# A change to a kernel

A Trainium2 kernel in raw Bass. Each change is traced through the code before it is run; then its result is given, and at the end why.

## The inputs

From the reference program:

~~~python
kernel_name = 'mk_cond_seq_d2_seqx_r8_58cd03'
~~~

The reference program's inputs, by name, type and shape:

~~~text
x: float32 [2, 512, 128]
cond_1024: float32 [2, 128]
L0_cond_ln1_g: float32 [128]
L0_cond_ln1_b: float32 [128]
L0_cond_ln2_g: float32 [128]
L0_cond_ln2_b: float32 [128]
L0_cond_ada_w: float32 [128, 768]
L0_cond_ada_b: float32 [768]
L0_cond_grid_wq: float32 [128, 128]
L0_cond_grid_wk: float32 [128, 128]
L0_cond_grid_wv: float32 [128, 128]
L0_cond_grid_wo: float32 [128, 128]
L0_cond_reg_wq: float32 [128, 128]
L0_cond_reg_wk: float32 [128, 128]
L0_cond_reg_wv: float32 [128, 128]
L0_cond_reg_wo: float32 [128, 128]
L0_cond_ent_wq: float32 [128, 128]
L0_cond_ent_wk: float32 [128, 128]
L0_cond_ent_wv: float32 [128, 128]
L0_cond_ent_wo: float32 [128, 128]
L0_cond_sem_wq: float32 [128, 128]
L0_cond_sem_wk: float32 [128, 128]
L0_cond_sem_wv: float32 [128, 128]
L0_cond_sem_wo: float32 [128, 128]
L0_cond_fus_wg: float32 [512, 4]
L0_cond_fus_bg: float32 [4]
L0_cond_fus_wo: float32 [128, 128]
L0_cond_ffn_w1: float32 [128, 512]
L0_cond_ffn_w2: float32 [512, 128]
L0_cond_ffn_w3: float32 [128, 512]
L1_cond_norm_g: float32 [128]
L1_cond_norm_b: float32 [128]
L1_cond_Wq: float32 [128, 128]
L1_cond_bq: float32 [128]
L1_cond_Wk: float32 [128, 128]
L1_cond_bk: float32 [128]
L1_cond_Wv: float32 [128, 128]
L1_cond_bv: float32 [128]
L1_cond_emb_W: float32 [128, 256]
L1_cond_emb_b: float32 [256]
L1_cond_sn_g: float32 [128]
L1_cond_sn_b: float32 [128]
L1_cond_out_W: float32 [128, 128]
L1_cond_out_b: float32 [128]
~~~

## The kernel

This version passes the check below. Parts that the changes do not touch are left out, as marked.

~~~python
from contextlib import ExitStack
import concourse.bass as bass
from concourse import mybir
F32 = mybir.dt.float32
BF16 = mybir.dt.bfloat16
ALU = mybir.AluOpType
ACT = mybir.ActivationFunctionType
AX = mybir.AxisListType
P = 128
B, S, D = 2, 512, 128
T = B * S
NT = T // P
QT = S // P
H, DH = 16, 8
G = 4
NG = H // G
# ... lines 17 to 25 left out
STEPS = 2 * B * NG
VW = 32
WARM = 20
LOOPED = STEPS // 4 - 1
C_GAIN, C_BIAS, C_NG, C_NB, C_BK, C_COND, C_ADA, C_END = 0, 3, 6, 7, 8, 9, 11, 17
A_W, A_GW, A_ID, A_HM, A_LM, A_END = 17, 17 + 768, 17 + 1024, 17 + 1152, 17 + 1280, 17 + 1304
R_G, R_BQ, R_BV, R_OB, R_COND, R_FB, R_END = 0, 256, 384, 512, 640, 896, 900
W_WO, W_FWO, W_FWG, W_W1, W_W3, W_W2, W_QV, W_K, W_OUT, W_END = (
    0, 512, 640, 656, 1168, 1680, 2192, 2448, 2576, 2704)
def program(nc, x, pk_a, pk_b, pk_c, rows, cst_bf, stk_c, stk_o, out):
    ctx = ExitStack()
    with ctx:
# ... lines 38 to 41 left out
        qk_dram = [[nc.dram_tensor(f"qk_{t}{s}", [B * NG, G, DH, TERMS, S], BF16).ap() for s in "kq"] for t in "gs"]
        x_sb = sb("x_sb", [P, NT, D])
# ... lines 44 to 46 left out
        rw = sb("rw", [P, R_END])
# ... lines 48 to 51 left out
        vc = sb("vc", [P, 2, B * NG, QT, G * DH])
        vb = sb("vb", [P, 4, QT, G, VW])
        prod = sb("prod", [P, 5 * NT * D])
        parts_mem = sb("parts", [P, 4, 3, B, S], BF16)
        kv = sb("kv", [P, 5, 2, NT, D])
        ql = sb("ql", [P, 2, NT, D])
        o_sb = sb("o_sb", [P, 2, QT, B * NG + 1, G * DH])
        oev = sb("oev", [P, S])
# ... lines 60 to 71 left out
        ga = sb("ga", [P, 3, B])
        ba = sb("ba", [P, 3, B])
        gr = sb("gr", [P, B, 2 * D])
        ls = sb("ls", [P, 5 * NT * H])
        lsm = sb("lsm", [P, 2, NT * H])
        wop = sb("wop", [P, B, 4, D + 4])
# ... lines 78 to 83 left out
        o_loc = pv[:, 1:4:2]
        woT_sb = oev[:, :].rearrange("p (i c) -> p i c", i=4)
        ident = pa[:, A_ID:A_ID + P]
# ... lines 87 to 89 left out
        oT_sb = kvf[:, 0:2048].rearrange("p (n i c) -> p n i c", n=QT, i=4)
        xh = kvf[:, 2048:3072].rearrange("p (t d) -> p t d", t=NT)
        nT = kvf[:, 3072:4096].rearrange("p (b s) -> p b s", b=B)
# ... lines 93 to 96 left out
        ctx_sb = kvf[:, 8192:8448].rearrange("p (b d) -> p b d", b=B)
        kx = kvf[:, 8448:9472].rearrange("p (b s) -> p b s", b=B)
        u_sb = a_buf.rearrange("p n g s -> p (n g s)").rearrange("p (f b s) -> p f b s", f=FT, b=B)
        kt_sb = prod[:, 0:1024].rearrange("p (t d) -> p t d", t=NT)
        qT_sb = prod[:, 1024:2048].rearrange("p (b s) -> p b s", b=B)
        hT = prod[:, 2048:3072].rearrange("p (b s) -> p b s", b=B)
# ... lines 103 to 115 stand in the diff
            return ps[:, i, :]
        names = """warm_in warmed x0_in x1_in pa_in wqk_in wb_in wo_in wc_in rw_in cst_in grid0_out sem0_out grid1_out sem1_out kv_moved out_done
          dve_chain act_chain gp_chain tanh_c siluT silb_ready ada_mm gr_mm ga_ready gr_ready var1 rstd1 xh1_ready xT1
# ... lines 119 to 125 stand in the diff
        sm = {n: sem(n) for n in names}
        load_done = [sem(f"load_done{u}") for u in range(4)]
        v_done = [sem(f"v_done{u}") for u in range(4)]
        m_done = [sem(f"m_done{u}") for u in range(4)]
        def chainer(eng, s):
            count = [0]
            def link(ins):
                count[0] += 1
                ins.then_inc(s, 1)
                eng.wait_ge(s, count[0])
            return link
# ... lines 137 to 139 left out
        def _(sp):
            xs = x.rearrange("b (t p) d -> b p t d", p=P)
            sp.dma_start(x_sb[:, 0:QT, :], xs[0]).then_inc(sm["x0_in"], 16)
            sp.dma_start(pa[:, :], pk_a).then_inc(sm["pa_in"], 16)
            sp.dma_start(x_sb[:, QT:NT, :], xs[1]).then_inc(sm["x1_in"], 16)
            sp.dma_start(wb[:, 0:512], pk_b[:, 0:512]).then_inc(sm["wqk_in"], 16)
            sp.dma_start(rw[:, :], rows).then_inc(sm["rw_in"], 16)
# ... lines 147 to 153 left out
            def parts_out(i):
                b, n = i // 4, i % 4
                ty, side = n // 2, n % 2
                dst = qk_dram[ty][side].rearrange("(b g) h d j q -> b (g h d) j q", b=B)[b]
                runs = ((5, 1, 0), (3, 2, 0), (0, 3, 0)) if side else ((0, 3, 0), (3, 2, 1), (5, 1, 2))
                for k, (j0, c, first) in enumerate(runs):
                    sp.wait_ge(sm[f"part{k + 1}"], i + 1)
                    src = parts_mem[:, n, first:first + (c if side else 1), b, :]
                    sp.dma_start(dst[:, j0:j0 + c, :], src if side else src.broadcast_to([P, c, S])) \
                        .then_inc(qk_out[ty][b], 16)
            def load(u, bg):
                for side in range(2):
                    src = qk_dram[u % 2][side].rearrange("n h d j q -> n (d j) h q")
                    sp.dma_start(stk[0:DATA, u, side, :, :], src[bass.ds(bg, 1)].rearrange("o r h q -> (o r) h q")) \
# ... lines 168 to 170 left out
            def max_rows(step, u):
                sp.wait_ge(sm["mt_evac"], step + 1)
                sp.dma_start(stk[MROW:ROWS, u, 1, :, :],
                             mrow[:, u % 2, :].unsqueeze(1).broadcast_to([3 * G, G, S])).then_inc(m_done[u], 16)
            def neighbours():
                sp.wait_ge(sm["tok_act"], 3 * NT)
                for slot, to, at, edge, tile_to, tile_at in ((0, 1, 0, 0, 1, 0), (2, 0, 1, P - 1, 0, 1)):
                    far = P - 1 - edge
                    end = (NT - 1) * (edge > 0)
                    for dst, src in ((kv[to:to + P - 1, slot], kv[at:at + P - 1, 1]),
# ... lines 181 to 183 left out
                        sp.dma_start(dst, src).then_inc(sm["kv_moved"], 16)
# ... lines 185 to 198 left out
            for ty in range(2):
                sp.wait_ge(qk_out[ty][1], OUTS)
            def steps(it, last):
                for u in range(4):
                    n = 4 * it + u
                    if not (last and u == 3):
                        max_rows(n + 1, (u + 1) % 4)
                    if not last:
# ... lines 207 to 211 left out
            for b in range(B):
                sp.wait_ge(sm["o_ready"], b + 1)
                sp.dma_start(out[b].rearrange("(t p) d -> p t d", p=P), x_sb[:, QT * b:QT * (b + 1), :]) \
# ... lines 215 to 217 left out
        def _(gp):
            link = chainer(gp, sm["gp_chain"])
            link(gp.memset(mhalf[:, :], -0.5))
            def inv_std(k, eps, t0, t1, var, ready):
                gp.wait_ge(*var)
                link(gp.tensor_scalar(rstd[:, k, t0:t1], mv[:, k, t0:t1, 1], eps, None, ALU.add))
# ... lines 224 to 240 left out
            for n in range(5):
                ins = gp.tensor_tensor(pv[:, n], kv[:, n, 0], ql[:, 0 if n < 3 else 1], ALU.mult)
            link(ins)
            pg = prod[:, :].rearrange("p (g d) -> p g d", d=DH)
            link(gp.tensor_tensor(pg[:, :, 0:4], pg[:, :, 0:4], pg[:, :, 4:8], ALU.add))
            link(gp.tensor_tensor(pg[:, :, 0:2], pg[:, :, 0:2], pg[:, :, 2:4], ALU.add))
            link(gp.tensor_tensor(ls[:, :].unsqueeze(2), pg[:, :, 0:1], pg[:, :, 1:2], ALU.add))
            lr = ls[:, 0:3 * NT * H].rearrange("p (n h) -> p n h", h=H)
            gp.tensor_tensor(lr, lr, lmask.unsqueeze(2).broadcast_to([P, 3 * NT, H]), ALU.add).then_inc(sm["loc_scores"], 1)
# ... lines 250 to 254 left out
            gp.tensor_tensor(l5[:, 0:3, :], l5[:, 0:3, :], lsm[:, 0:1, :].broadcast_to([P, 3, NT * H]), ALU.subtract)
            gp.tensor_tensor(l5[:, 3:5, :], l5[:, 3:5, :], lsm[:, 1:2, :].broadcast_to([P, 2, NT * H]), ALU.subtract) \
                .then_inc(sm["loc_soft"], 1)
            gp.wait_ge(sm["loc_exp"], 1)
            link(gp.tensor_tensor(lsm[:, :, :], l5[:, 0:4:3, :], l5[:, 1:5:3, :], ALU.add))
            gp.tensor_tensor(lsm[:, 0, :], lsm[:, 0, :], l5[:, 2, :], ALU.add).then_inc(sm["loc_sum"], 1)
            for n in range(5):
                w = ls[:, n * NT * H:(n + 1) * NT * H].unsqueeze(2).broadcast_to([P, NT * H, DH])
                ins = gp.tensor_tensor(pv[:, n].rearrange("p t (h d) -> p (t h) d", d=DH),
                                       kv[:, n, 1].rearrange("p t (h d) -> p (t h) d", d=DH), w, ALU.mult)
            link(ins)
            link(gp.tensor_tensor(pv[:, 0], pv[:, 0], pv[:, 1], ALU.add))
            gp.tensor_tensor(o_loc[:, 0], pv[:, 0], pv[:, 2], ALU.add)
            link(gp.tensor_tensor(o_loc[:, 1], pv[:, 3], pv[:, 4], ALU.add))
            gp.wait_ge(sm["loc_inv"], 4)
            for a in range(2):
                o8 = o_loc[:, a].rearrange("p t (h d) -> p (t h) d", d=DH)
                ins = gp.tensor_tensor(o8, o8, lsm[:, a, :].unsqueeze(2).broadcast_to([P, NT * H, DH]), ALU.mult)
            ins.then_inc(sm["loc_out"], 1)
            gp.wait_ge(sm["rw_in"], 16)
            cond = rw[:, R_COND:R_COND + 256].rearrange("p (b d) -> p b d", b=B)
            gp.tensor_scalar(cgh, cond, 0.5, None, ALU.mult)
            link(gp.tensor_tensor(cgb, cond, rw[:, R_OB:R_OB + P].unsqueeze(1).broadcast_to([P, B, D]), ALU.mult))
            for b in range(B):
                inv_std(1, 1e-6, QT * b, QT * (b + 1), (sm["var2"], b + 1), sm["rstd2"])
            for b in range(B):
# ... lines 281 to 283 left out
                gp.tensor_tensor(xgb[:, t, :], x_sb[:, t, :], cgb[:, b:b + 1, :].broadcast_to([P, QT, D]), ALU.add) \
# ... lines 285 to 287 left out
        def max_evac(act, step, par):
            act.wait_ge(sm["mt_ready"], step + 1)
            act.activation(mrow[:, par, :], bank(7)[0:3 * G, 0:S // 2].bitcast(BF16), ACT.Copy).then_inc(sm["mt_evac"], 1)
        @block.scalar
        def _(act):
            link = chainer(act, sm["act_chain"])
            act.sem_inc(sm["st_free"], 2)
            act.wait_ge(sm["pa_in"], 16)
            act.activation(sil[:, 0, :], pa[:, C_COND:C_COND + B], ACT.Tanh, scale=0.5).then_inc(sm["tanh_c"], 1)
            act.wait_ge(sm["ga_ready"], 1)
            for b in range(B):
                act.wait_ge(sm["xT1"], b + 1)
                act.activation(nxb[:, b, :], bank(b), ACT.Identity, scale=ga[:, 0, b:b + 1],
                               bias=ba[:, 0, b:b + 1]).then_inc(sm["nx_ready"], 1)
            act.wait_ge(sm["warmed"], 1)
            for i in range(9):
                if i < 8:
                    b, n = i // 4, i % 4
                    act.wait_ge(sm["qk_mm"], i + 1)
                    act.activation(parts_mem[:, n, 0, b, :], bank(4 + n), ACT.Copy, scale=SCALE if n % 2 else 1.0) \
                        .then_inc(sm["part1"], 1)
                if i >= 1:
                    b, n = (i - 1) // 4, (i - 1) % 4
                    act.wait_ge(sm["resid1"], i)
                    act.activation(parts_mem[:, n, 1, b, :], resid[(i - 1) % 3], ACT.Copy).then_inc(sm["part2"], 1)
            for t in range(NT):
                act.wait_ge(sm["tok_mm"], t + 1)
                bk = bank(2 + t % 4)
                act.activation(ql[:, :, t, :], bk[:, 0:256].rearrange("p (a d) -> p a d", a=2), ACT.Copy, scale=SCALE) \
                    .then_inc(sm["tok_act"], 1)
                act.activation(vc[:, :, NG * (t // QT):NG * (t // QT + 1), t % QT, :],
                               bk[:, 256:512].rearrange("p (a g c) -> p a g c", a=2, g=NG), ACT.Copy) \
                    .then_inc(sm["tok_act"], 1)
                if t == 5:
                    act.wait_ge(sm["woT"], 1)
                    act.activation(woT_sb, bank(7).rearrange("p (i c) -> p i c", i=4), ACT.Copy).then_inc(sm["woT_sb"], 1)
            act.wait_ge(sm["part3"], 8)
            for j in range(NT, 3 * NT):
                act.wait_ge(sm["tok_mm"], j + 1)
                src = bank(2 + j % 4)
                if j < 2 * NT:
                    dst = kv[:, 1:4:2, :, j - NT, :]
                    act.activation(dst, src.rearrange("p (n a d) -> p n a d", n=2, a=2), ACT.Copy).then_inc(sm["tok_act"], 1)
                else:
                    act.activation(kv[:, 4, :, j - 2 * NT, :], src[:, 0:256].rearrange("p (a d) -> p a d", a=2), ACT.Copy) \
# ... lines 333 to 335 left out
            def o_evac(n):
                act.wait_ge(sm["a_free"], 4 * n + 2)
                act.wait_ge(sm["ot_ready"], n + 1)
                act.activation(oev[:, :], bank(6), ACT.Copy).then_inc(sm["o_evac"], 1)
            def steps(it, last):
                for u in range(4):
                    n = 4 * it + u
                    for kt in range(QT):
                        act.wait_ge(sm["a_free"], 4 * n + kt + 1)
                        for p in range(2):
                            act.wait_ge(sm["st_ready"], 8 * n + 2 * kt + p + 1)
                            act.activation(a_buf[:, kt % 2, 2 * p:2 * p + 2, :], ps[:, 2 + 2 * p:4 + 2 * p, :], ACT.Exp) \
                                .then_inc(sm["st_free"], 1)
                            if kt == 0 and p == 1:
# ... lines 350 to 363 stand in the diff
            with act.Fori(0, LOOPED) as it:
                steps(it, False)
            steps(LOOPED, True)
# ... lines 367 to 373 stand in the diff
                act.wait_ge(sm["h_mm"], n + 1)
                if n >= 2:
                    act.wait_ge(sm["h_v"], n - 1)
                act.activation(th[:, n % 2], bank(2 + 2 * (n % 2)), ACT.Tanh, scale=0.5).then_inc(sm["h_tanh"], 1)
            def nx3(b):
                act.wait_ge(sm["xT3"], b + 1)
                act.activation(nT[:, b, :], bank(LAST[b][0]), ACT.Identity, scale=pa[:, C_NG:C_NG + 1],
                               bias=pa[:, C_NB:C_NB + 1]).then_inc(sm["nx3"], 1)
            def k_exp(b):
                act.wait_ge(sm["k_max"], b + 1)
                act.activation(kx[:, b, :], bank(LAST[b][2]), ACT.Exp, bias=ksm[:, b, 2:3],
                               accum_out=ksm[:, b, 3:4]).then_inc(sm["k_exp"], 1)
            def q_exp(b):
                act.wait_ge(sm["q_max"], b + 1)
                qb = q_sb[:, QT * b:QT * (b + 1), :]
                act.activation(qb, qb, ACT.Exp).then_inc(sm["q_exp"], 1)
            def k_copy(b):
                act.wait_ge(sm["kt_mm"], b + 1)
                act.activation(kt_sb[:, QT * b:QT * (b + 1), :], bank(LAST[b][2]).rearrange("p (t d) -> p t d", t=QT),
                               ACT.Copy).then_inc(sm["kt_sb"], 1)
            def q_copy(b):
                act.wait_ge(sm["qT"], b + 1)
                act.activation(qT_sb[:, b, :], bank(LAST[b][0]), ACT.Copy).then_inc(sm["qT_sb"], 1)
            def h4(b):
                act.wait_ge(sm["xT4"], b + 1)
                act.activation(hT[:, b, :], bank(LAST[b][0]), ACT.Identity, scale=ga[:, 2, b:b + 1],
# ... lines 400 to 413 stand in the diff
            h_tanh(1, 0)
            h_tanh(1, 1)
            nx3(0)
            h_tanh(1, 2)
            k_exp(0)
# ... lines 419 to 430 left out
        def _(dve):
            link = chainer(dve, sm["dve_chain"])
            def stats(k, t, src):
                link(dve.bn_stats(bst[:, t, :], src))
                return dve.bn_aggr(mv[:, k, t, :], bst[:, t, :])
            def normalise(k, t, dst, src):
                return dve.tensor_scalar(dst, src, mv[:, k, t, 0:1], rstd[:, k, t:t + 1], ALU.subtract, ALU.mult)
            dve.memset(parts_mem[:, 0, 0, 0, :], 0.0).then_inc(sm["warm_in"], 1)
            for b in range(B):
                dve.wait_ge(sm[f"x{b}_in"], 16)
                for t in range(QT * b, QT * (b + 1)):
                    ins = dve.bn_stats(bst[:, t, :], x_sb[:, t, :])
                link(ins)
# ... lines 444 to 447 left out
            link(dve.scalar_tensor_tensor(sil[:, 1, :], sil[:, 0, :], 1.0, pa[:, C_COND:C_COND + B], ALU.add, ALU.mult))
            dve.tensor_scalar(sil[:, 2, :], sil[:, 1, :], 0.5, None, ALU.mult).then_inc(sm["siluT"], 1)
            dve.wait_ge(sm["siluT"], 1)
            dve.tensor_copy(silb[:, :, :], sil[:, 2, :].unsqueeze(2).broadcast_to([P, B, P])).then_inc(sm["silb_ready"], 1)
            for b in range(B):
                dve.wait_ge(sm["var1"], b + 1)
                dve.wait_ge(sm["rstd1"], b + 1)
                for t in range(QT * b, QT * (b + 1)):
                    normalise(0, t, xh1[:, t, :], x_sb[:, t, :]).then_inc(sm["xh1_ready"], 1)
            dve.wait_ge(sm["ada_mm"], 1)
            link(dve.tensor_tensor(ada[:, :, :], bank(2)[:, 0:12].rearrange("p (j b) -> p j b", b=B),
                                   pa[:, C_ADA:C_ADA + 6].unsqueeze(2).broadcast_to([P, 6, B]), ALU.add))
            sc = ada[:, 0:3, :]
            dve.scalar_tensor_tensor(ga[:, :, :], sc, 1.0,
                                     pa[:, C_GAIN:C_GAIN + 3].unsqueeze(2).broadcast_to([P, 3, B]), ALU.add, ALU.mult)
            link(dve.scalar_tensor_tensor(ba[:, :, :], sc, 1.0,
                                          pa[:, C_BIAS:C_BIAS + 3].unsqueeze(2).broadcast_to([P, 3, B]), ALU.add, ALU.mult))
            dve.tensor_tensor(ba[:, :, :], ba[:, :, :], ada[:, 3:6, :], ALU.add).then_inc(sm["ga_ready"], 1)
            dve.wait_ge(sm["gr_mm"], 1)
            dve.wait_ge(sm["rw_in"], 16)
            link(dve.tensor_tensor(gr[:, :, :], bank(3).rearrange("p (b c) -> p b c", b=B),
                                   rw[:, R_G:R_G + 256].unsqueeze(1).broadcast_to([P, B, 256]), ALU.add))
            dve.tensor_scalar(gr[:, :, D:2 * D], gr[:, :, D:2 * D], 0.5, None, ALU.mult).then_inc(sm["gr_ready"], 1)
            for i in range(9):
                if i < 8:
# ... lines 473 to 476 left out
                    dve.scalar_tensor_tensor(resid[i % 3], bank(4 + n), SCALE if n % 2 else 1.0, parts_mem[:, n, 0, b, :],
                                             ALU.mult, ALU.subtract).then_inc(sm["resid1"], 1)
                if i >= 1:
# ... lines 480 to 482 left out
                    dve.tensor_tensor(parts_mem[:, n, 2, b, :], resid[(i - 1) % 3], parts_mem[:, n, 1, b, :], ALU.subtract) \
                        .then_inc(sm["part3"], 1)
            def row_max(step, r, par):
                dve.wait_ge(sm["s_ready"], 16 * step + r + 1)
                dve.tensor_reduce(mneg[:, par, r:r + 1], bank(r % 2), AX.X, ALU.max, negate=True) \
                    .then_inc(sm["s_max"], 1)
            def split(step, par, k):
                m = mneg[:, par, :].rearrange("p (h q) -> p q h", h=G)
                r = mres[:, par, :].rearrange("p (h q) -> p q h", h=G)
                if k == 0:
                    dve.wait_ge(sm["s_max"], 16 * (step + 1))
# ... lines 494 to 497 left out
                elif k == 1:
                    dve.tensor_tensor(r, m, mprt[:, par, :, 0, :], ALU.subtract).then_inc(sm["split_step"], 1)
                elif k == 2:
                    dve.tensor_copy(mprt[:, par, :, 1, :], r).then_inc(sm["split_step"], 1)
                elif k == 3:
                    dve.tensor_tensor(r, r, mprt[:, par, :, 1, :], ALU.subtract).then_inc(sm["split_step"], 1)
                else:
                    dve.tensor_copy(mprt[:, par, :, 2, :], r).then_inc(sm["m_split"], 1)
            def o_inv(n):
                t7 = bank(7).rearrange("p (n c) -> p n c", c=VW)
                dve.wait_ge(sm["ot_ready"], n + 2)
                dve.reciprocal(orec[:, :].unsqueeze(2), t7[:, :, DH:DH + 1]).then_inc(sm["o_rec"], 1)
            def o_norm(n, ty, slot):
                t4d = bank(7).rearrange("p (q h c) -> p q h c", q=QT, c=VW)
                dve.wait_ge(sm["o_rec"], n + 1)
                dst = o_sb[:, ty, :, bass.ds(slot, 1), :].rearrange("p q o (h d) -> p q (o h) d", d=DH)
                inv = orec[:, :].rearrange("p (q h) -> p q h", q=QT).unsqueeze(3).broadcast_to([P, QT, G, DH])
                dve.tensor_tensor(dst, t4d[:, :, :, 0:DH], inv, ALU.mult).then_inc(sm["o_norm"], 1)
            def fold():
                dve.wait_ge(sm["fold_mm"], 1)
                for i, n, bk in ((0, 3, 6), (3, 1, 7)):
                    src = bank(bk)[:, 0:n * (D + 4)].rearrange("p (i c) -> p i c", i=n)
                    for b in range(B):
                        dve.tensor_tensor(wop[:, b, i:i + n, 0:D], src[:, :, 0:D],
                                          gr[:, b:b + 1, 0:D].broadcast_to([P, n, D]), ALU.mult)
                    ins = dve.tensor_copy(wop[:, :, i:i + n, D:D + 4],
                                          src[:, :, D:D + 4].unsqueeze(1).broadcast_to([P, B, n, 4]))
                ins.then_inc(sm["fold_sb"], 1)
                dve.wait_ge(sm["fold_sb"], 1)
# ... lines 527 to 534 left out
            def steps(it, last):
                for u in range(4):
                    n = 4 * it + u
                    ahead = not (last and u >= 2)
                    for kt in range(QT):
                        for r in range(4 * kt, 4 * kt + 4):
                            if ahead:
# ... lines 542 to 549 stand in the diff
                                o_norm(n, (u + 1) % 2, 2 * it + (u + 1) // 2)
                            if last and (u, r) in ((0, 11), (0, 15), (1, 3), (1, 7)):
                                c = NT * H // 4 * (2 * u + (r % 8 == 7 or r == 15))
# ... lines 553 to 588 stand in the diff
                    ins = dve.bn_stats(bst[:, QT * b + t, :], src[:, t, :])
                link(ins)
                for t in range(QT):
                    ins = dve.bn_aggr(mv[:, k, QT * b + t, :], bst[:, QT * b + t, :])
                ins.then_inc(ready, 1)
            def xhat(k, b, src, var, inv, ready):
                dve.wait_ge(inv, b + 1)
                dve.wait_ge(var, b + 1)
                for t in range(QT):
                    normalise(k, QT * b + t, xh[:, QT * b + t, :], src[:, t, :]).then_inc(ready, 1)
            def tiles(b):
                return x_sb[:, QT * b:QT * (b + 1), :]
            def stats2(b):
                dve.wait_ge(sm["x1_step"], 16 * (b + 1))
                norm_stats(1, b, tiles(b), sm["var2"])
            def xh2(b):
                xhat(1, b, tiles(b), sm["var2"], sm["rstd2"], sm["xh2_ready"])
            with dve.Fori(0, LOOPED) as it:
                steps(it, False)
            l5 = ls[:, :].rearrange("p (n c) -> p n c", n=5)
            dve.wait_ge(sm["loc_scores"], 1)
# ... lines 610 to 620 stand in the diff
                dve.scalar_tensor_tensor(hv[:, n % 2], th[:, n % 2], 1.0, bank(2 + 2 * (n % 2)), ALU.add, ALU.mult) \
                    .then_inc(sm["h_v"], 1)
                dve.wait_ge(sm["h_v"], n + 1)
                dve.tensor_tensor(u_sb[:, f, b, :], hv[:, n % 2], bank(3 + 2 * (n % 2)), ALU.mult).then_inc(sm["u_ready"], 1)
            def x2(b):
                dve.wait_ge(sm["y_mm"], b + 1)
                hb = xh[:, QT * b:QT * (b + 1), :]
                link(dve.tensor_tensor(hb, bank(6).rearrange("p (t d) -> p t d", t=QT),
                                       gr[:, b:b + 1, D:2 * D].broadcast_to([P, QT, D]), ALU.mult))
                dve.tensor_tensor(tiles(b), tiles(b), hb, ALU.add).then_inc(sm["x2_done"], 1)
# ... lines 631 to 634 left out
            def k_max(b):
                k = ksm[:, b, :]
                dve.wait_ge(sm["k_mm"], b + 1)
                link(dve.tensor_reduce(k[:, 0:1], bank(LAST[b][2]), AX.X, ALU.max))
                link(dve.tensor_tensor(k[:, 1:2], k[:, 0:1], pa[:, C_BK:C_BK + 1], ALU.add))
                dve.tensor_tensor(k[:, 2:3], pa[:, C_BK:C_BK + 1], k[:, 1:2], ALU.subtract).then_inc(sm["k_max"], 1)
            def heads(b):
                return q_sb[:, QT * b:QT * (b + 1), :].rearrange("p t (h d) -> p (t h) d", d=DH)
            def q_max(b):
                dve.wait_ge(sm["qv_mm"], b + 1)
                x0 = LAST[b][0]
                qv = ps[:, x0:x0 + 2, :].rearrange("p n (t c) -> p (n t) c", t=2)
                link(dve.tensor_tensor(q_sb[:, QT * b:QT * (b + 1), :], qv[:, :, 0:D],
                                       rw[:, R_BQ:R_BQ + P].unsqueeze(1).broadcast_to([P, QT, D]), ALU.add))
                link(dve.tensor_reduce(qmx[:, b, :], heads(b), AX.X, ALU.max))
                dve.tensor_tensor(heads(b), heads(b), qmx[:, b, :].unsqueeze(2).broadcast_to([P, QT * H, DH]), ALU.subtract) \
                    .then_inc(sm["q_max"], 1)
                dve.tensor_tensor(v_sb[:, QT * b:QT * (b + 1), :], qv[:, :, D:2 * D],
                                  rw[:, R_BV:R_BV + P].unsqueeze(1).broadcast_to([P, QT, D]), ALU.add) \
                    .then_inc(sm["qv_ready"], 1)
            def q_soft(b):
                dve.wait_ge(sm["q_exp"], b + 1)
                link(dve.tensor_reduce(qsm[:, b, :], heads(b), AX.X, ALU.add))
                link(dve.reciprocal(qsm[:, b, :], qsm[:, b, :]))
                dve.tensor_tensor(heads(b), heads(b), qsm[:, b, :].unsqueeze(2).broadcast_to([P, QT * H, DH]), ALU.mult) \
                    .then_inc(sm["q_ready"], 1)
            def context(b):
                dve.wait_ge(sm["k_exp"], b + 1)
                link(dve.reciprocal(ksm[:, b, 4:5], ksm[:, b, 3:4]))
                dve.wait_ge(sm["ctx_mm"], b + 1)
                dve.scalar_tensor_tensor(ctx_sb[:, b, :], bank(LAST[b][1])[:, 0:D], ksm[:, b, 4:5], hmask, ALU.mult, ALU.mult) \
# ... lines 666 to 673 left out
            def silu4(b):
                dve.wait_ge(sm["h4_tanh"], b + 1)
                dve.scalar_tensor_tensor(t4[:, b, :], t4[:, b, :], 1.0, hT[:, b, :], ALU.add, ALU.mult) \
                    .then_inc(sm["u4"], 1)
            def result(b):
                dve.wait_ge(sm["z_mm"], b + 1)
                dve.wait_ge(sm["gb_ready"], b + 1)
                hb = xh[:, QT * b:QT * (b + 1), :]
# ... lines 682 to 695 stand in the diff
            ffn(1, 1)
            xh3(0)
            ffn(1, 2)
            k_max(0)
            q_max(0)
            ffn(1, 3)
# ... lines 702 to 727 left out
        def _(pe):
            pe.sem_inc(sm["ot_ready"], 1)
            pe.sem_inc(sm["a_free"], 2)
            pe.wait_ge(sm["warm_in"], 1)
            for _ in range(WARM):
# ... lines 733 to 740 left out
            def transposes(bk, src, dst, ready, base):
                for t in range(QT):
                    pe.wait_ge(ready, base + t + 1)
                    ins = pe.transpose(bank(bk)[:, P * t:P * (t + 1)], src[:, base + t, :], ident)
                ins.then_inc(dst, 1)
# ... lines 746 to 757 left out
            def token_product(j, halves=(0, 1)):
                dst = bank(2 + j % 4)
                if halves[0] == 0:
                    if j == 0:
                        pe.wait_ge(sm["ga_ready"], 1)
                    elif j == 1:
                        pe.wait_ge(sm["gr_ready"], 1)
                    elif j < 4:
# ... lines 766 to 790 left out
            def wo_transposes():
                pe.wait_ge(sm["wo_in"], 16)
                for i in range(4):
                    ins = pe.transpose(bank(7)[:, P * i:P * (i + 1)], wc[:, W_WO + P * i:W_WO + P * (i + 1)], ident)
                ins.then_inc(sm["woT"], 1)
            def fold():
                pe.wait_ge(sm["woT_sb"], 1)
                for i in range(4):
                    dst = bank(6 + i // 3)[:, (D + 4) * (i % 3):(D + 4) * (i % 3 + 1)]
                    pe.matmul(dst[:, 0:D], woT_sb[:, i, :], wc[:, W_FWO:W_FWO + D], start=True, stop=True)
                    ins = pe.matmul(dst[:, D:D + 4], woT_sb[:, i, :], wc[:, W_FWG + 4 * i:W_FWG + 4 * (i + 1)],
                                    start=True, stop=True)
                ins.then_inc(sm["fold_mm"], 1)
            def score(u, r, step):
                h, q = r // QT, r % QT
                dst = bank(r % 2)
                if step is not None:
                    pe.wait_ge(sm["s_max"], 16 * step + r - 1)
# ... lines 809 to 812 left out
            def score_t(u, kt, h, step):
                if h % 2 == 0:
                    pe.wait_ge(sm["st_free"], 8 * step + 2 * kt + h // 2 + 1)
                dst = bank(2 + h)
                ins = pe.matmul(dst, stk[:, u, 0, h, P * kt:P * (kt + 1)], stk[:, u, 1, h, :], start=True, stop=u % 2 == 1)
                if u % 2 == 0:
                    ins = pe.matmul(dst[:, P * kt:P * (kt + 1)], ident_b, diag_b, start=False, stop=True)
                if h % 2 == 1:
                    ins.then_inc(sm["st_ready"], 1)
            def weighted(u, kt, step, half):
                if half == 0:
                    pe.wait_ge(sm["st_free"], 2 + 8 * step + 2 * kt + 2)
                    if kt == 0:
                        pe.wait_ge(sm["o_evac"], step + 1)
                q = slice(S // 2 * half, S // 2 * (half + 1))
                for h in range(G):
                    ins = pe.matmul(bank(6)[VW * h:VW * (h + 1), q], vb[:, u, kt, h, :],
                                    a_buf[:, kt % 2, h, q], start=kt == 0 and half == 0, stop=kt == QT - 1 and half == 1)
                if half == 1:
                    ins.then_inc(sm["a_free"], 1)
            def o_back(n):
                pe.wait_ge(sm["mt_evac"], n + 1)
                pe.wait_ge(sm["o_evac"], n + 1)
                for q in range(QT):
                    ins = pe.transpose(bank(7)[:, P * q:P * (q + 1)], oev[:, P * q:P * (q + 1)], ident)
                ins.then_inc(sm["ot_ready"], 1)
            def max_t(step, par, normed):
                pe.wait_ge(sm["m_split"], step + 1)
                if normed is not None:
                    pe.wait_ge(sm["o_norm"], normed)
# ... lines 843 to 849 left out
            for step in range(2):
                pe.wait_ge(load_done[step], LOADS)
                for r in range(4 * G):
# ... lines 853 to 856 left out
                    if step == 0 and r == 7:
                        fold()
                    if step == 1 and r == 8:
                        pe.wait_ge(sm["fold_sb"], 1)
                        max_t(0, 0, None)
            pe.wait_ge(m_done[0], 16)
# ... lines 863 to 905 stand in the diff
                    ahead = not (last and u >= 2)
                    w = (u + 2) % 4
                    for kt in range(QT):
                        if kt == 0 and ahead:
                            pe.wait_ge(load_done[w], LOADS * (it + 1 + (u >= 2)))
                        more = not (last and u == 3 and kt == 3)
                        if kt == 3 and more:
                            pe.wait_ge(m_done[(u + 1) % 4], 16 * (it + 1 + (u == 3)))
                        def st(h):
                            if more and kt < 3:
                                score_t(u, kt + 1, h, n)
                            elif more:
                                score_t((u + 1) % 4, 0, h, n + 1)
# ... lines 919 to 930 stand in the diff
                        s(1)
                        if kt == 0:
                            pe.wait_ge(v_done[u], it + 1)
                        weighted(u, kt, n, 0)
                        if kt == 1 and not (last and u == 3):
# ... lines 936 to 938 left out
                        st(3)
                        s(3)
                        weighted(u, kt, n, 1)
                        if kt == 0:
                            o_back(n)
# ... lines 944 to 954 stand in the diff
                if n >= 2:
                    pe.wait_ge(sm["u_ready"], n - 1)
                for k, w in enumerate((W_W1, W_W3)):
                    ins = pe.matmul(bank(2 + 2 * (n % 2) + k), wc[:, w + P * f:w + P * (f + 1)], nT[:, b, :],
                                    start=True, stop=True)
                ins.then_inc(sm["h_mm"], 1)
            def kqv(b):
                x0, x1, x2 = LAST[b]
                pe.wait_ge(sm["nx3"], b + 1)
                pe.wait_ge(sm["nx2"], B)
                pe.matmul(bank(x2), wc[:, W_K:W_K + D], nT[:, b, :], start=True, stop=True).then_inc(sm["k_mm"], 1)
                for t in range(QT):
                    ins = pe.matmul(ps[:, x0 + t // 2, 256 * (t % 2):256 * (t % 2 + 1)], nT[:, b, P * t:P * (t + 1)],
                                    wc[:, W_QV:W_QV + 256], start=True, stop=True)
                ins.then_inc(sm["qv_mm"], 1)
            def k_back(b):
                pe.wait_ge(sm["k_exp"], b + 1)
                for t in range(QT):
                    ins = pe.transpose(bank(LAST[b][2])[:, P * t:P * (t + 1)], kx[:, b, P * t:P * (t + 1)], ident)
                ins.then_inc(sm["kt_mm"], 1)
            def q_back(b):
                pe.wait_ge(sm["q_ready"], b + 1)
                pe.wait_ge(sm["qv_ready"], b + 1)
                for t in range(QT):
                    ins = pe.transpose(bank(LAST[b][0])[:, P * t:P * (t + 1)], q_sb[:, QT * b + t, :], ident)
                ins.then_inc(sm["qT"], 1)
            def context(b):
                pe.wait_ge(sm["kt_sb"], b + 1)
                pe.wait_ge(sm["qv_ready"], b + 1)
                for t in range(QT):
                    ins = pe.matmul(bank(LAST[b][1])[:, 0:D], kt_sb[:, QT * b + t, :], v_sb[:, QT * b + t, :],
# ... lines 986 to 993 left out
                ins.then_inc(sm["yl_mm"], 1)
            def last_product(b):
                pe.wait_ge(sm["u4"], b + 1)
                for t in range(QT):
                    ins = pe.matmul(bank(LAST[b][1])[:, P * t:P * (t + 1)], t4[:, b, P * t:P * (t + 1)],
# ... lines 999 to 1025 stand in the diff
            h_products(1, 1)
            xT3(0)
            h_products(1, 2)
            kqv(0)
            h_products(1, 3)
            k_back(0)
# ... lines 1032 to 1077 left out
    return (np.eye(P, dtype=np.float32), hmask, lmask.reshape(P, 3 * NT), cst_bf.astype(bf),
            stk_c.reshape(MROW - DATA, -1).astype(bf), stk_o.reshape(3 * G, -1).astype(bf))
def kernel(**inputs):
# ... lines 1081 to 1091 left out
    cols = np.stack([l0["ln1_g"], l0["ln2_g"], l1["sn_g"], l0["ln1_b"], l0["ln2_b"], l1["sn_b"], l1["norm_g"], l1["norm_b"],
                     l1["bk"], cond[0], cond[1], block(ab, 1), block(ab, 4), block(eb, 0), block(ab, 0), block(ab, 3),
# ... lines 1094 to 1100 left out
    w2 = l0["ffn_w2"].reshape(FT, P, D).transpose(1, 0, 2).reshape(P, FT * D)
# ... lines 1102 to 1104 left out
    arrays = {"x": a["x"], "pk_a": pk_a, "pk_b": pk_b, "pk_c": pk_c, "rows": np.broadcast_to(row, (P, R_END)),
# ... lines 1106 to 1109 left out
    args.append(nc.dram_tensor("out", (B, S, D), F32, kind="ExternalOutput").ap())
# ... lines 1111 to 1113 left out
~~~

## The check

Each version is built for the chip and then run in the instruction-level simulator with its race detector on. The run must end, and the outputs must be finite and agree with the reference within bounds. A version can fail by a data race, a semaphore race, a deadlock, NaN or inf, wrong values, a read of memory that it has not written, or a refusal by the build. The simulator fills memory that was never written with NaN and refuses most reads of bytes that still belong to an earlier tile.

## Change 1, to the kernel above

~~~diff
--- before.py
+++ after.py
@@ -103,13 +103,16 @@
         t4 = prod[:, 3072:4096].rearrange("p (b s) -> p b s", b=B)
         xgb = prod[:, 4096:5120].rearrange("p (t d) -> p t d", t=NT)
         rowmx = ql[:, 0].rearrange("p t d -> p (t d)")
-        gate = rowmx[:, 0:32].rearrange("p (b t c) -> p b t c", b=B, t=QT)
-        gate_r = rowmx[:, 32:48].rearrange("p (b n t) -> p b n t", b=B, n=2)
+        gate = rowmx[:, 0:32].rearrange("p (k j c) -> p k j c", k=NT // 2, j=2)
+        gate_r = rowmx[:, 32:48].rearrange("p (k n j) -> p k n j", k=NT // 2, n=2)
+        gate_3 = rowmx[:, 48:80].rearrange("p (k j c) -> p k j c", k=NT // 2, j=2)
         qmx = rowmx[:, 96:224].rearrange("p (b c) -> p b c", b=B)
         qsm = rowmx[:, 224:352].rearrange("p (b c) -> p b c", b=B)
         ksm = rowmx[:, 352:368].rearrange("p (b c) -> p b c", b=B)
         cgb = rowmx[:, 368:624].rearrange("p (b d) -> p b d", b=B)
         cgh = rowmx[:, 624:880].rearrange("p (b d) -> p b d", b=B)
+        OUT_BANKS = ((0, 1, 7), (2, 3, 4), (0, 1, 7), (0, 1, 7))
+        OW = D + 4
         LAST = ((0, 1, 7), (2, 3, 4))
         ps = ctx.enter_context(nc.psum_tensor("ps", [P, 8, 512], F32))
         def bank(i):
@@ -119,7 +122,7 @@
           nx_ready nxs_ready qk_mm part1 resid1 part2 part3 tok_mm tok_act ones_set
           primed s_ready s_max split_step m_split mt_ready mt_evac st_ready st_free a_free o_evac ot_ready o_norm o_rec
           loc_scores loc_max loc_soft loc_exp loc_sum loc_inv loc_out
-          woT woT_sb fold_mm fold_sb oT oT_sb p_mm logits gate_exp x1_step l_mm
+          woT woT_sb fold_mm fold_sb oT oT_sb p_mm logits gate_exp x1_step
           var2 rstd2 xh2_ready xT2 nx2 h_mm h_tanh h_v u_ready y_mm x2_done
           var3 rstd3 xh3_ready xT3 nx3 qv_mm k_mm q_max qv_ready q_exp q_ready k_max k_exp kt_mm kt_sb ctx_mm ctx_sb qT qT_sb
           yl_mm var4 rstd4 xh4_ready xT4 h4 h4_tanh u4 z_mm o_ready gb_ready""".split()
@@ -350,14 +353,12 @@
                                 o_evac(n)
                             if kt == 2 and p == 0 and not (last and u == 3):
                                 max_evac(act, n + 1, (u + 1) % 2)
-                            if last and u == 3 and kt == 0 and p == 1:
-                                gate_exp(0)
                         if last and u == 0 and kt == 1:
                             act.wait_ge(sm["loc_soft"], 1)
                             act.activation(ls[:, :], ls[:, :], ACT.Exp).then_inc(sm["loc_exp"], 1)
-            def gate_exp(b):
-                act.wait_ge(sm["logits"], b + 1)
-                act.activation(gate[:, b], gate[:, b], ACT.Exp).then_inc(sm["gate_exp"], 1)
+            def gate_exp(k):
+                act.wait_ge(sm["logits"], k + 1)
+                act.activation(gate[:, k], gate[:, k], ACT.Exp).then_inc(sm["gate_exp"], 1)
             act.wait_ge(sm["grid1_out"], OUTS)
             act.wait_ge(sm["sem1_out"], OUTS)
             act.wait_ge(sm["primed"], 1)
@@ -367,7 +368,7 @@
             o_evac(STEPS)
             def nx2(b):
                 act.wait_ge(sm["xT2"], b + 1)
-                act.activation(nT[:, b, :], bank(b), ACT.Identity, scale=ga[:, 1, b:b + 1],
+                act.activation(nT[:, b, :], bank((5, 0)[b]), ACT.Identity, scale=ga[:, 1, b:b + 1],
                                bias=ba[:, 1, b:b + 1]).then_inc(sm["nx2"], 1)
             def h_tanh(b, f):
                 n = FT * b + f
@@ -400,14 +401,22 @@
                                bias=ba[:, 2, b:b + 1]).then_inc(sm["h4"], 1)
                 act.wait_ge(sm["h4"], b + 1)
                 act.activation(t4[:, b, :], hT[:, b, :], ACT.Tanh, scale=0.5).then_inc(sm["h4_tanh"], 1)
+            def o_copy(t):
+                act.wait_ge(sm["oT"], t + 1)
+                act.activation(oT_sb[:, t % QT], bank(5 + t % 2).rearrange("p (i c) -> p i c", i=4), ACT.Copy) \
+                    .then_inc(sm["oT_sb"], 1)
+            for t in range(QT):
+                o_copy(t)
+            gate_exp(0)
+            o_copy(4)
+            gate_exp(1)
+            for t in range(5, NT):
+                o_copy(t)
+            gate_exp(2)
             nx2(0)
             h_tanh(0, 0)
             h_tanh(0, 1)
-            for t in range(QT, NT):
-                act.wait_ge(sm["oT"], t + 1)
-                act.activation(oT_sb[:, t % QT], bank((7, 0)[t % 2]).rearrange("p (i c) -> p i c", i=4), ACT.Copy) \
-                    .then_inc(sm["oT_sb"], 1)
-            gate_exp(1)
+            gate_exp(3)
             h_tanh(0, 2)
             h_tanh(0, 3)
             nx2(1)
@@ -542,8 +551,6 @@
                                 row_max(n + 2, r, u % 2)
                             if r < 5 and not (last and u == 3):
                                 split(n + 1, (u + 1) % 2, r)
-                            if last and u == 3 and r == 4:
-                                x1_pair(0)
                             if r == 4:
                                 o_inv(n)
                             if r == 5:
@@ -553,36 +560,33 @@
                                 dve.wait_ge(sm["loc_sum"], 1)
                                 dve.reciprocal(lsm[:, :, c:c + NT * H // 4], lsm[:, :, c:c + NT * H // 4]) \
                                     .then_inc(sm["loc_inv"], 1)
-                    if last and u == 2:
-                        for t in range(QT):
-                            dve.wait_ge(sm["oT"], t + 1)
-                            dve.tensor_copy(oT_sb[:, t], bank(0).rearrange("p (i c) -> p i c", i=4)).then_inc(sm["oT_sb"], 1)
-                        gate_logits(0)
-            def gate_logits(b):
-                g = gate[:, b]
-                dve.wait_ge(sm["l_mm"], b + 1)
-                link(dve.tensor_tensor(g, bank(1)[:, 0:4 * QT].rearrange("p (t c) -> p t c", t=QT),
-                                       rw[:, R_FB:R_FB + 4].unsqueeze(1).broadcast_to([P, QT, 4]), ALU.add))
-                link(dve.tensor_reduce(gate_r[:, b, 0], g, AX.X, ALU.max))
-                dve.tensor_tensor(g, g, gate_r[:, b, 0].unsqueeze(2).broadcast_to([P, QT, 4]), ALU.subtract) \
+            def gate_logits(k):
+                g, g3 = gate[:, k], gate_3[:, k]
+                b0, _, b3 = OUT_BANKS[k]
+                dve.wait_ge(sm["p_mm"], 2 * (k + 1))
+                first3 = ps[:, b0:b0 + 2, 0:3 * OW].rearrange("p j (i c) -> p j c i", i=3)
+                fourth = bank(b3)[:, 0:2 * OW].rearrange("p (j c) -> p j c", j=2)
+                dve.tensor_reduce(g, first3[:, :, D:OW, :], AX.X, ALU.add)
+                link(dve.tensor_tensor(g3, fourth[:, :, D:OW], rw[:, R_FB:R_FB + 4].unsqueeze(1).broadcast_to([P, 2, 4]),
+                                       ALU.add))
+                link(dve.tensor_tensor(g, g, g3, ALU.add))
+                link(dve.tensor_reduce(gate_r[:, k, 0], g, AX.X, ALU.max))
+                dve.tensor_tensor(g, g, gate_r[:, k, 0].unsqueeze(2).broadcast_to([P, 2, 4]), ALU.subtract) \
                     .then_inc(sm["logits"], 1)
-            def gates(b):
-                g = gate[:, b]
-                dve.wait_ge(sm["gate_exp"], b + 1)
-                link(dve.tensor_reduce(gate_r[:, b, 1], g, AX.X, ALU.add))
-                link(dve.reciprocal(gate_r[:, b, 1], gate_r[:, b, 1]))
-                link(dve.tensor_tensor(g, g, gate_r[:, b, 1].unsqueeze(2).broadcast_to([P, QT, 4]), ALU.mult))
             def x1_pair(k):
-                if k % 2 == 0:
-                    gates(k // 2)
+                g = gate[:, k]
+                dve.wait_ge(sm["gate_exp"], k + 1)
+                link(dve.tensor_reduce(gate_r[:, k, 1], g, AX.X, ALU.add))
+                link(dve.reciprocal(gate_r[:, k, 1], gate_r[:, k, 1]))
+                link(dve.tensor_tensor(g, g, gate_r[:, k, 1].unsqueeze(2).broadcast_to([P, 2, 4]), ALU.mult))
                 for m in range(8):
-                    t, i = 2 * k + m % 2, m // 2
-                    if m < 2:
-                        dve.wait_ge(sm["p_mm"], t + 1)
-                    else:
+                    j, i = m % 2, m // 2
+                    t = 2 * k + j
+                    if m >= 2:
                         dve.wait_ge(sm["x1_step"], 8 * k + m - 1)
-                    dve.scalar_tensor_tensor(x_sb[:, t, :], bank(t % 2)[:, P * i:P * (i + 1)],
-                                             gate[:, t // QT, t % QT, i:i + 1], x_sb[:, t, :], ALU.mult, ALU.add) \
+                    src = bank(OUT_BANKS[k][j])[:, OW * i:OW * i + D] if i < 3 else \
+                        bank(OUT_BANKS[k][2])[:, OW * j:OW * j + D]
+                    dve.scalar_tensor_tensor(x_sb[:, t, :], src, g[:, j, i:i + 1], x_sb[:, t, :], ALU.mult, ALU.add) \
                         .then_inc(sm["x1_step"], 1)
             def norm_stats(k, b, src, ready):
                 for t in range(QT):
@@ -610,11 +614,8 @@
             link(dve.tensor_tensor(lsm[:, :, :], l5[:, 0:4:3, :], l5[:, 1:5:3, :], ALU.max))
             dve.tensor_tensor(lsm[:, 0, :], lsm[:, 0, :], l5[:, 2, :], ALU.max).then_inc(sm["loc_max"], 1)
             steps(LOOPED, True)
-            x1_pair(1)
-            stats2(0)
             o_inv(STEPS)
             o_norm(STEPS, 1, B * NG)
-            xh2(0)
             def ffn(b, f):
                 n = FT * b + f
                 dve.wait_ge(sm["h_tanh"], n + 1)
@@ -682,14 +683,21 @@
                 link(dve.tensor_tensor(hb, bank(LAST[b][1]).rearrange("p (t d) -> p t d", t=QT),
                                        cgh[:, b:b + 1, :].broadcast_to([P, QT, D]), ALU.mult))
                 dve.tensor_tensor(tiles(b), hb, xgb[:, QT * b:QT * (b + 1), :], ALU.add).then_inc(sm["o_ready"], 1)
+            gate_logits(0)
+            gate_logits(1)
+            x1_pair(0)
+            x1_pair(1)
+            stats2(0)
+            gate_logits(2)
+            xh2(0)
+            x1_pair(2)
             ffn(0, 0)
             ffn(0, 1)
-            gate_logits(1)
+            gate_logits(3)
             ffn(0, 2)
-            x1_pair(2)
-            ffn(0, 3)
             x1_pair(3)
             stats2(1)
+            ffn(0, 3)
             xh2(1)
             x2(0)
             ffn(1, 0)
@@ -863,43 +871,6 @@
             pe.wait_ge(sm["tok_act"], 4 * NT)
             for h in range(G):
                 score_t(0, 0, h, 0)
-            def out_t(t):
-                b, q = t // QT, t % QT
-                if t == 0:
-                    pe.wait_ge(sm["loc_out"], 1)
-                    pe.wait_ge(sm["s_max"], 16 * STEPS)
-                elif t == QT:
-                    pe.wait_ge(sm["o_norm"], STEPS + 1)
-                elif t == QT + 1:
-                    pe.wait_ge(sm["nx2"], 1)
-                else:
-                    pe.wait_ge(sm["oT_sb"], t - b)
-                def tile(ty):
-                    first = b * NG + 1
-                    return o_sb[:, ty, q, first:first + NG, :].rearrange("p g c -> p (g c)")
-                srcs = [tile(0), o_loc[:, 0, t, :], o_loc[:, 1, t, :], tile(1)]
-                for i, src in enumerate(srcs):
-                    ins = pe.transpose(bank((7, 0)[t % 2] if b else 0)[:, P * i:P * (i + 1)], src, ident)
-                ins.then_inc(sm["oT"], 1)
-            def gate_product(t):
-                b = t // QT
-                pe.wait_ge(sm["oT_sb"], t + 1)
-                if t == QT:
-                    pe.wait_ge(sm["x1_step"], 16)
-                for i in range(4):
-                    ins = pe.matmul(bank(1)[:, 4 * (t % QT):4 * (t % QT + 1)], oT_sb[:, t % QT, i, :], wop[:, b, i, D:D + 4],
-                                    start=i == 0, stop=i == 3)
-                if t % QT == QT - 1:
-                    ins.then_inc(sm["l_mm"], 1)
-            def out_product(t):
-                b = t // QT
-                pe.wait_ge(sm["logits"], b + 1)
-                if t >= 2:
-                    pe.wait_ge(sm["x1_step"], 8 * (t // 2) - (t % 2 == 0))
-                for i in range(4):
-                    ins = pe.matmul(bank(t % 2)[:, P * i:P * (i + 1)], oT_sb[:, t % QT, i, :], wop[:, b, i, 0:D],
-                                    start=True, stop=True)
-                ins.then_inc(sm["p_mm"], 1)
             def steps(it, last):
                 for u in range(4):
                     n = 4 * it + u
@@ -919,12 +890,6 @@
                         def s(i):
                             if ahead:
                                 score(w, 4 * kt + i, n + 2)
-                            elif u == 2 and 4 * kt + i in (2, 5, 8, 11):
-                                out_t((4 * kt + i) // 3)
-                            elif u == 2 and 4 * kt + i in (4, 7, 10, 13):
-                                gate_product((4 * kt + i) // 3 - 1)
-                            elif u == 3 and 4 * kt + i in (0, 1, 9, 10):
-                                out_product({0: 0, 1: 1, 9: 2, 10: 3}[4 * kt + i])
                         s(0)
                         st(0)
                         st(1)
@@ -944,11 +909,36 @@
             with pe.Fori(0, LOOPED) as it:
                 steps(it, False)
             steps(LOOPED, True)
-            pe.wait_ge(sm["o_norm"], STEPS)
-            pe.wait_ge(sm["o_evac"], STEPS + 1)
-            for q in range(QT):
-                ins = pe.transpose(bank(7)[:, P * q:P * (q + 1)], oev[:, P * q:P * (q + 1)], ident)
-            ins.then_inc(sm["ot_ready"], 1)
+            def out_t(t):
+                b, q = t // QT, t % QT
+                if t == 0:
+                    pe.wait_ge(sm["loc_out"], 1)
+                elif t == 1:
+                    pe.wait_ge(sm["o_evac"], STEPS + 1)
+                else:
+                    pe.wait_ge(sm["oT_sb"], t - 1)
+                if t == QT:
+                    pe.wait_ge(sm["o_norm"], STEPS + 1)
+                def tile(ty):
+                    first = b * NG + 1
+                    return o_sb[:, ty, q, first:first + NG, :].rearrange("p g c -> p (g c)")
+                srcs = [tile(0), o_loc[:, 0, t, :], o_loc[:, 1, t, :], tile(1)]
+                for i, src in enumerate(srcs):
+                    ins = pe.transpose(bank(5 + t % 2)[:, P * i:P * (i + 1)], src, ident)
+                ins.then_inc(sm["oT"], 1)
+            def out_product(t):
+                k, j = t // 2, t % 2
+                pe.wait_ge(sm["oT_sb"], t + 1)
+                if k == 0:
+                    pe.wait_ge(sm["s_max"], 16 * STEPS)
+                    pe.wait_ge(sm["o_norm"], STEPS + 1)
+                elif k >= 2:
+                    pe.wait_ge(sm["x1_step"], 8 if k == 2 else 24)
+                for i in range(4):
+                    bk, c = (OUT_BANKS[k][j], OW * i) if i < 3 else (OUT_BANKS[k][2], OW * j)
+                    ins = pe.matmul(bank(bk)[:, c:c + OW], oT_sb[:, t % QT, i, :], wop[:, t // QT, i, :],
+                                    start=True, stop=True)
+                ins.then_inc(sm["p_mm"], 1)
             def h_products(b, f):
                 n = FT * b + f
                 pe.wait_ge(sm["nx2"], b + 1)
@@ -999,27 +989,36 @@
                                     wc[:, W_OUT:W_OUT + D], start=True, stop=True)
                 ins.then_inc(sm["z_mm"], 1)
             def xT2(b):
-                pe.wait_ge(sm["x1_step"], 16 * (b + 1))
-                transposes(b, xh, sm["xT2"], sm["xh2_ready"], QT * b)
+                transposes((5, 0)[b], xh, sm["xT2"], sm["xh2_ready"], QT * b)
             def xT3(b):
                 transposes(LAST[b][0], xh, sm["xT3"], sm["xh3_ready"], QT * b)
             def xT4(b):
                 transposes(LAST[b][0], xh, sm["xT4"], sm["xh4_ready"], QT * b)
             pe.wait_ge(sm["wc_in"], 16)
+            out_t(0)
+            out_t(1)
+            pe.wait_ge(sm["o_norm"], STEPS)
+            for q in range(QT):
+                ins = pe.transpose(bank(7)[:, P * q:P * (q + 1)], oev[:, P * q:P * (q + 1)], ident)
+            ins.then_inc(sm["ot_ready"], 1)
+            out_t(2)
+            out_product(0)
+            out_t(3)
+            out_product(1)
+            out_product(2)
+            out_t(4)
+            out_product(3)
+            for t in range(5, NT):
+                out_t(t)
+            out_product(4)
+            out_product(5)
             xT2(0)
             h_products(0, 0)
             h_products(0, 1)
-            for t in range(QT, NT):
-                out_t(t)
-                if t > QT:
-                    gate_product(t - 1)
-            gate_product(NT - 1)
-            h_products(0, 2)
-            out_product(4)
-            out_product(5)
-            h_products(0, 3)
             out_product(6)
             out_product(7)
+            h_products(0, 2)
+            h_products(0, 3)
             ffn_out(pe, 0)
             xT2(1)
             h_products(1, 0)
~~~

### Trace

1. Hunks in order.
   - Views: `gate`, `gate_r` become per pair k, `gate_3` is `rowmx[:, 48:80]`; `OUT_BANKS`, `OW` = 132 are new.
   - Names: `l_mm` goes.
   - ACT: `gate_exp(0)` leaves the loop; `nx2` reads bank 5 or 0; `o_copy(t)` reads bank 5 + t%2, writes `oT_sb[:, t % QT]`, increments `oT_sb`.
   - DVE: the `u == 2` evacuation and in-loop `x1_pair(0)` go; `gate_logits`/`x1_pair` work on pairs of tiles, with a new tail order.
   - PE: `gate_product` goes; `out_t` and `out_product` move after the loop, on banks 5/6 and `OUT_BANKS`; `xT2` writes bank 5 or 0 and loses its `x1_step` wait; a new tail order.

2. Constants. STEPS = 2·2·4 = 16, LOOPED = 3. `ot_ready` starts at 1 and gains one per `o_back(n)`, giving 17 after step 15. The final transposes make it 18, which `o_inv(16)` awaits (n + 2). `o_evac(16)` awaits `a_free` ≥ 66 = 2 + 64 and `ot_ready` ≥ 17. Both are reachable.

3. Are banks 2 to 6 free for the first products and transposes? The last `weighted` waits `st_free` ≥ 2 + 120 + 6 + 2 = 130, which is all Exp reads of banks 2 to 5. `out_t(1)` waits `o_evac` ≥ 17, so bank 6 has been read by `o_evac(16)`. These close.

4. Sources of `out_t(0..3)`: `o_sb` slots 1 to 4, last written by `o_norm(8)`, and `o_loc`. `loc_out` rests on `loc_inv` ≥ 4, raised by DVE in step 13, after `o_norm(8)` on that strict FIFO queue. Tiles 4 to 7 need slot 8 of type 1, which is `o_norm(16)`: `if t == QT: pe.wait_ge(sm["o_norm"], STEPS + 1)` closes it.

5. Bank 7. `pe.wait_ge(sm["o_norm"], STEPS)` precedes the final transposes, and `out_product(0)` waits `o_norm` ≥ 17 before overwriting bank 7, and `s_max` ≥ 256 before banks 0 and 1. DVE issues `o_inv`, `o_norm(16)` before `gate_logits(0)`, so there is no cycle.

6. Product layout. Tile t = 0: bank 0 columns 0, 132, 264, ending at 396 of 512; bank 7 columns 0 to 132. Tile 1: bank 1 and bank 7 columns 132 to 264. Each matmul has `start=True, stop=True`; `first_mm` clears bits, not data, per the Trainium skill's PSUM page, and nothing accumulates later. Shapes match `wop[..., D + 4]`.

7. `gate_logits(k)` waits `p_mm` ≥ 2(k+1). `first3[:, :, D:OW, :]` is [P, 2, 4, 3] over banks b0, b0+1, reduced on the innermost axis to [P, 2, 4]; `fourth` is the only PSUM input of its instruction. `g` comes from the reduce one instruction before the linked add; that link returns after the add, which completes behind the reduce on the FIFO queue. `gate_3` (48 to 80) lies between `gate_r` (32 to 48) and `qmx` (96). Its bytes are written before being read. Clear.

8. The `oT_sb` slots. `o_copy(4)` overwrites slot 0, read by `out_product(0)`; it waits `oT` ≥ 5, raised by `out_t(4)`, issued after products 0 to 2. `o_copy(5)` waits for `out_t(5)`, issued after product 3; slots 2 and 3 follow. PE matmuls finish in program order, so these are ordered.

9. Banks 5 and 6 among the `out_t` calls. `out_t(t)` waits `oT_sb` ≥ t − 1, so `o_copy(t − 2)`, the last reader of that bank, is done: t = 2 waits 1, t = 5 waits 4, t = 7 waits 6. What about the next writers after `out_t(6)` and `out_t(7)`?

10. Bank 5. `out_t(6)` writes it and `o_copy(6)` reads it, raising `oT_sb` to 7. PE then runs `out_t(7)` (waits `oT_sb` ≥ 6), `out_product(4)` (≥ 5, `x1_step` ≥ 8), `out_product(5)` (≥ 6), then `xT2(0)`: `transposes((5, 0)[b], xh, sm["xT2"], sm["xh2_ready"], QT * b)`, writing bank 5. PE's strongest own wait covers `o_copy(5)`, not `o_copy(6)`. `out_product(6)`, the first wait for 7, is issued later.

11. Does `xh2_ready` carry `o_copy(6)` indirectly? DVE order: `gate_logits(0)`, `gate_logits(1)`, `x1_pair(0)`, `x1_pair(1)`, `stats2(0)`, `gate_logits(2)`, `xh2(0)`, `x1_pair(2)`. Their ACT-related waits are `gate_exp` ≥ 1 and ≥ 2; ACT raises the second before `o_copy(5)`. `gate_logits(2)` waits `p_mm` ≥ 6, whose products need `oT_sb` ≥ 6. `rstd2` comes from GpSimd after `var2`, which DVE raises. `gate_exp` ≥ 3, issued by ACT behind `o_copy(7)`, is awaited only in `x1_pair(2)`, after `xh2(0)`. No path includes completion of `o_copy(6)`. ACT's read of bank 5 and PE's transposes into bank 5 are unordered, in the same partitions. The earlier `xT2(0)` had bank 0; the moved bank brought in this hazard. The Trainium skill's PSUM page says same-bank, same-quadrant access by two engines needs a semaphore guard.

12. Could values still be right? In usual timing `o_copy(6)` ends while DVE is still computing statistics, so results may well match; the missing order remains for a race detector.

13. Remaining banks. `out_product(4)` waits `x1_step` ≥ 8, so pair 0's reads of banks 0, 1, 7 are done; `out_product(6)` waits 24 for pair 2. `h_products(0, 0)` on banks 2 and 3 waits `nx2` ≥ 1, which follows `xh2(0)`, itself behind `x1_pair(1)` and `stats2(0)`'s `x1_step` ≥ 16. Bank 5 for `h_products(0, 1)` follows `nx2(0)`. `xT2(1)` on bank 0 follows `xh2(1)`, behind `stats2(1)` and `x1_step` ≥ 32. Bank 6 in `ffn_out` has its deciding lines left out here; `x2` shows the bank.

14. Deadlock. ACT: copies 0 to 3, `gate_exp(0)`, copy 4, `gate_exp(1)`, copies 5 to 7, `gate_exp(2)`. Product 3 needs only copy 3, so `logits` reaches 2 without ACT beyond that; product 5 needs copy 5. Later `gate_logits(3)` needs product 7, which needs `x1_step` ≥ 24, from `x1_pair(2)` before `ffn(0, 0)`. ACT `gate_exp(3)` precedes `h_tanh(0, 2)`, and DVE issues `gate_logits(3)` before `ffn(0, 2)`. No cycle appears.

15. Weighing. Space, shapes, counts and progress hold in the printed lines. The one fault is the unordered pair in bank 5: `o_copy(6)` on ACT against `xT2(0)` on PE, with `oT_sb` ≥ 7 awaited only afterwards. The forecast is a data race; a pass would need the detector to let this pair by because its times lie apart.

Verdict before the run: it fails with a data race (chance of passing: 14 in 100).

### Result

The version failed with a data race.

~~~text
PsumBankConflict: PSUM bank conflict (core 0): PE WRITE(ps) and the earlier Activation READ(ps) both use PSUM bank 5, partitions 0-31, and nothing orders them: the earlier instruction is Activation instruction #223 and engine PE is only synchronized with Activation instructions through #222.
Prior Instruction I-840 : ACT Activation wait:S[oT]>=7 out=[dt.float32@kv_set+1024:[[10240, 128], [1, 512]]] in=[dt.float32@ps_set+2560:[[4096, 128], [1, 512]], 0, 1, 0] func=ActivationFunctionType.Copy  update:S[oT_sb]++1
Current Instruction I-3407 :  PE Matmult wait:S[xh2_ready]>=1 out=[dt.float32@ps_set+2560:[[4096, 128], [1, 128]]] in=[dt.float32@pa_set+1041:[[1321, 128], [1, 128]], dt.float32@kv_set+2048:[[10240, 128], [1, 128]]] start_tensor_calc=True stop_tensor_calc=True is_transpose=True tile_size=(128, 128) tile_position=(0, 0) 
~~~

## Trying a fix

Step 10 found this. The prior instruction is `o_copy(6)`, with `oT` >= 7, reading bank 5; the current one is the first transpose of `xT2(0)`, with `xh2_ready` >= 1. PE is ordered only through Activation #222; #223 is the copy. PE must await `oT_sb` >= 7 before that transpose.

~~~diff
--- before.py
+++ after.py
@@ -990,4 +990,6 @@
                 ins.then_inc(sm["z_mm"], 1)
             def xT2(b):
+                if b == 0:
+                    pe.wait_ge(sm["oT_sb"], NT - 1)
                 transposes((5, 0)[b], xh, sm["xT2"], sm["xh2_ready"], QT * b)
             def xT3(b):
~~~

`NT - 1` is 7, the count reached when `o_copy(6)` completes, so bank 5 is read before PE overwrites it. `o_copy(6)` needs only `out_t(6)`, issued earlier, and `gate_exp(1)`, whose logits need products 0 to 3, so no cycle forms. The eighth increment follows the seventh on ACT. Bank 6 is covered later by `out_product(7)`, which awaits 8. The remaining risk is a second fault, hidden behind this one, perhaps in left-out lines. Chance of passing: 88 in 100.

The patched version passed the check.

The pass confirms that awaiting `oT_sb` ≥ 7 orders `xT2(0)` behind `o_copy(6)`, and the check found no second fault in the patched version; it was not run on a chip. The patch cures the fault and adds no more order than needed: `NT - 1` leaves `o_copy(7)` free to overlap the transposes. All of the change stays. The printed lines show no other place to mend.

## Why change 1 failed

The deciding rule is from the Trainium skill's PSUM page: accesses by two engines to one bank and quadrant must be ordered by a semaphore. Before the change, `xT2(0)` wrote bank 0, and `pe.wait_ge(sm["x1_step"], 16 * (b + 1))` ordered it behind DVE's reads there. The page reports `PSUM_COLLISION` and wrong read data on overlap, so a chip is exposed; an actual overlap was not run.

The trace in hindsight. Steps 10 and 11 decided it, and the message bears them out.

Step 12's "usual timing" is a guess and was not run. Step 13 left bank 6 in `ffn_out` open because its lines are left out, and step 14 found no cycle. The patched version's pass settles for the check that bank 6 raises no complaint, that the tail does not deadlock, and that the new `OUT_BANKS` layout gives values within bounds. The trace named no second fault, and none showed.

To carry over. When a PSUM write moves to another bank, find the last accesses by other engines to that bank in the quadrants it touches. Check that the writer waits for each one's own count, or for a semaphore raised only after that access has completed. An earlier count, or a semaphore from a chain that does not pass through that read, does not order it.
